# A change to a kernel

A Trainium2 kernel in raw Bass. Each change is traced through the code before it is run; then its result is given, and at the end why.

## The inputs

From the reference program:

~~~python
kernel_name = 'mk_hybrid_d1_jaxref_r8_04bc92'
~~~

The reference program's inputs, by name, type and shape:

~~~text
L0_attn_a_x: float32 [4, 1024, 128]
L0_attn_a_W_q: float32 [128, 64]
L0_attn_a_W_k: float32 [128, 64]
L0_attn_a_W_v: float32 [128, 64]
L0_attn_a_W_o: float32 [64, 128]
L0_attn_b_time_decay: float32 [128]
L0_attn_b_time_mix_k: float32 [128]
L0_attn_b_time_mix_v: float32 [128]
L0_attn_b_time_mix_r: float32 [128]
L0_attn_b_Wk: float32 [128, 128]
L0_attn_b_Wv: float32 [128, 128]
L0_attn_b_Wr: float32 [128, 128]
L0_attn_b_Wo: float32 [128, 128]
L0_ffn_router_W: float32 [128, 8]
L0_ffn_router_b: float32 [8]
L0_ffn_W1: float32 [8, 128, 512]
L0_ffn_b1: float32 [8, 512]
L0_ffn_W2: float32 [8, 512, 128]
L0_ffn_b2: float32 [8, 128]
~~~

## The kernel

This version passes the check below. Parts that the changes do not touch are left out, as marked.

~~~python
from contextlib import ExitStack
import concourse.bass as bass
from concourse import mybir
ALU = mybir.AluOpType
ACT = mybir.ActivationFunctionType
F32 = mybir.dt.float32
BF16 = mybir.dt.bfloat16
I32 = mybir.dt.int32
AX_X = mybir.AxisListType.X
P = 128
GT = 4
EPS = 1e-5
ROUND = 16582912.0
NB = 3
ND = 16
NW = 8
RW = 132
RSTD = P
NMR = P + 1
GATE = P + 2
IDC = P + 3
NOWHERE = 65536
NORM_BATCHES = [[0], [1], [2, 3], [4, 5], [6, 7]]
ROUTE_BATCHES = [[0], [1], [2], [3], [4], [5], [6, 7]]
STAGES = [(3, 9), (5, 8), (6, 22)]
CHOOSE_AT, COUNT_AT, TABLE_AT = 2, 4, 5
def after(eng, sem, n):
    if n > 0:
        eng.wait_ge(sem, n)
def batch_of(batches, g):
    return next(b for b, groups in enumerate(batches) if g in groups)
def batch_ending(batches, g):
    return next((b for b, groups in enumerate(batches) if groups[-1] == g), None)
def hybrid_block(nc, x, w_q, w_k, w_v, w_o, time_decay, mix_v, mix_r, rw_v, rw_r, rw_o,
                 router_w, router_b, w1b, w2, b2, out):
    B, T, D = x.shape
    H = w_q.shape[1]
    E, _, W1C = w1b.shape
    DF = w2.shape[1]
    assert D == P and 2 * H == P
    TOK = B * T
    NT = TOK // P
    NG = NT // GT
    assert T // P // GT == 2
    assert NORM_BATCHES[-1][-1] == ROUTE_BATCHES[-1][-1] == NG - 1
    C = DF // P
    ST = NT + E - 1
    GW = GT * P
    YC = P + 1 + E
    VC = H + E
    KC = VC + H
    LASTB = len(ROUTE_BATCHES) - 1
    LASTG = NG - 1
# ... lines 54 to 57 left out
    CAP = TOK + P
    SPARE = E - 1
    SR = E * CAP + SPARE * P
    x_tok = x.rearrange("b t d -> (b t) d")
    out_tok = out.rearrange("b t d -> (b t) d")
    sorted_rows = [nc.dram_tensor(f"sorted{l}", [SR, RW], F32).ap() for l in range(2)]
    x_mid = nc.dram_tensor("x_mid", [TOK, D], F32).ap()
    x_src = [x_tok, x_mid]
    x_new = [x_mid, out_tok]
    with ExitStack() as ctx:
        def sb(name, shape, dt=F32):
            return ctx.enter_context(nc.sbuf_tensor(name, shape, dt))
        def sem(name):
            return ctx.enter_context(nc.semaphore(name))
        def psum(name, shape):
            return ctx.enter_context(nc.psum_tensor(name, shape, F32))
# ... lines 74 to 83 left out
        before = sb("before", [P, P], BF16)
        ones_bf = sb("ones_bf", [P, P], BF16)
        ones_col = sb("ones_col", [P, 1])
        neg_half = sb("neg_half", [P, 2 * GT])
        unread = sb("unread", [P, 2 * GT])
        rev8 = sb("rev8", [P, E])
# ... lines 90 to 92 left out
        wc = sb("wc", [P, 3 * H + E])
        wo_lo = sb("wo_lo", [H, D])
        woT = sb("woT", [P, H])
        wox = sb("wox", [P, YC])
        vec = sb("vec", [P, 3])
        mix_c = sb("mix_c", [P, 2])
        edec = sb("edec", [P, 1])
        decay = sb("decay", [P, 1])
        rwv = sb("rwv", [P, P])
        rwr = sb("rwr", [P, P])
        rwo = sb("rwo", [P, P])
        rwoT = sb("rwoT", [P, P])
        wx = sb("wx", [P, 2, P])
        wp = sb("wp", [P, 2, P])
        rtb = sb("rtb", [P, E])
        b2b = sb("b2b", [P, E, D])
        w2s = sb("w2s", [P, E, C, D])
        rows = sb("rows", [P, NT, RW])
        stats1 = sb("stats1", [P, NT, 6])
        stats2 = sb("stats2", [P, NT, 6])
        mv1 = sb("mv1", [P, NT, 2])
        mv2 = sb("mv2", [P, NT, 2])
        nmean1 = sb("nmean1", [P, NT])
        nmean2 = sb("nmean2", [P, NT])
        veps1 = sb("veps1", [P, NT])
        veps2 = sb("veps2", [P, NT])
        rstd1 = sb("rstd1", [P, NT])
        std1 = sb("std1", [P, NT])
        nmr1 = sb("nmr1", [P, NT])
        xn = [sb(f"xn{p}", [P, GT, D]) for p in range(2)]
        xnT = [sb(f"xnT{p}", [P, GW]) for p in range(2)]
        x2T = [sb(f"x2T{p}", [P, GW]) for p in range(2)]
        ex = sb("ex", [P, GW])
        rl = sb("rl", [P, GW])
        qk = [sb(f"qk{p}", [P, GW]) for p in range(2)]
        vT = [sb(f"vT{p}", [VC, GW]) for p in range(2)]
        kv = [sb(f"kv{p}", [P, GT, KC]) for p in range(2)]
        zT = [sb(f"zT{p}", [H, GW]) for p in range(2)]
        op = [sb(f"op{p}", [P, GW]) for p in range(2)]
        am = sb("am", [P, GT, P])
        state = [sb(f"state{p}", [H, GT, H]) for p in range(2)]
        dmax = sb("dmax", [P, NT])
        rden = sb("rden", [P, NT])
        sc = [sb(f"sc{p}", [P, 1 + GW]) for p in range(2)]
        sg = sb("sg", [P, GT, D])
        tm = sb("tm", [P, GT, D])
        lold = sb("lold", [P, NT, E])
# ... lines 140 to 167 left out
        pad16 = sb("pad16", [16, P // 16, RW])
        xs = [sb(f"xs{b}", [P, RW]) for b in range(ND)]
        xsn = [sb(f"xsn{b}", [P, D]) for b in range(NB)]
        xsT = [sb(f"xsT{b}", [P, P]) for b in range(NB)]
        w1s = [sb(f"w1s{b}", [P, W1C]) for b in range(NW)]
        hT = [sb(f"hT{b}", [P, C, P]) for b in range(NB)]
        ys = [sb(f"ys{b}", [P, D]) for b in range(ND)]
        s_const = sem("s_const")
# ... lines 176 to 188 left out
        BOTH = "st1 rs1 xn xT xTe st2 rs2 lead oh pos posb place xnew lgs".split()
        AS = {n: sem(f"a_{n}") for n in BOTH + ("qkp vp rel v phi z zq kvT kv scores am upd state o oe y "
                                                "dmax rden lold lnew").split()}
        BS = {n: sem(f"b_{n}") for n in BOTH + "scan mix sig vm x2T x2Te logits lnew".split()}
# ... lines 193 to 206 left out
        s_xsn = sem("s_xsn")
# ... lines 208 to 216 left out
        def stage_of_batch(b):
            return next(s for s, (last, _) in enumerate(STAGES) if b <= last)
        def stage_slots(s):
            first = sum(n for _, n in STAGES[:s])
            return range(first, first + STAGES[s][1])
        def stage_of_slot(i):
            return next(s for s in range(len(STAGES)) if i in stage_slots(s))
        def rows_of_stage(s):
            return GT * sum(len(groups) for b, groups in enumerate(ROUTE_BATCHES) if stage_of_batch(b) == s)
        def tiles(g):
            return slice(g * GT, (g + 1) * GT)
        def span(groups):
            return slice(groups[0] * GT, (groups[-1] + 1) * GT)
        def val(t):
            return rows[:, t, 0:D]
        def column(c, t):
            return rows[:, t, c:c + 1].rearrange("p t o -> p (t o)")
        def per_tile(a, n):
            return a.unsqueeze(2).to_broadcast([P, n, E])
        def dmas(l, i, nbuf):
            return 16 * (l * len(range(i % nbuf, ST, nbuf)) + i // nbuf + 1)
        def ring_total(l, b, nbuf):
            return 16 * l * len(range(b, ST, nbuf))
        def in_16(a):
            return a.rearrange("(p r) w -> p r w", p=16)
        def fill_rows(eng, l, e):
            r = eng.value_load(ends[0:1, e:e + 1], min_val=0, max_val=E * CAP - P)
            eng.dma_start(in_16(sorted_rows[l][bass.ds(r, P), :]), pad16[:]).then_inc(s_fill[l], 16)
        block = ctx.enter_context(nc.Block())
        @block.sync
        def _(sp):
            def load_x(l, g):
                src = x_src[l].rearrange("(n p) d -> p n d", p=P)
                sp.dma_start(rows[:, tiles(g), 0:D], src[:, tiles(g), :]).then_inc(s_x_in[g], 16)
            def load_xs(l, i):
                after(sp, s_sct[i % ND], dmas(l, i, ND) - 16)
                r = sp.value_load(rtab[0:1, i:i + 1], min_val=0, max_val=SR - P)
                sp.dma_start(xs[i % ND][:], sorted_rows[l][bass.ds(r, P), :]).then_inc(s_xs[i % ND], 16)
            for l in range(2):
                load_x(l, 0)
# ... lines 257 to 294 left out
        def _(pool):
            nc.gpsimd.memset(neg_half[:], -0.5)
            nc.gpsimd.memset(ident[:], 0.0)
            nc.gpsimd.memset(center[:], -1.0 / P)
            nc.gpsimd.memset(ones_col[:], 1.0).then_inc(s_memset, 1)
            pool.wait_ge(s_memset, 1)
            nc.gpsimd.affine_select(out=ident[:], in_=ident[:], compare_op=ALU.not_equal, fill=1.0, base=0,
                                    pattern=[[-1, P]], channel_multiplier=1)
            nc.gpsimd.affine_select(out=center[:], in_=center[:], compare_op=ALU.not_equal, fill=1.0 - 1.0 / P,
                                    base=0, pattern=[[-1, P]], channel_multiplier=1).then_inc(s_const, 1)
            def late_constants():
# ... lines 306 to 311 left out
                nc.gpsimd.memset(pad16[:, :, IDC:IDC + 1].bitcast(I32), NOWHERE).then_inc(s_pad, 1)
                pool.wait_ge(s_pad, 1)
                nc.gpsimd.affine_select(out=causal[:], in_=causal[:], compare_op=ALU.is_ge, fill=0.0, base=0,
                                        pattern=[[1, P]], channel_multiplier=-1)
# ... lines 316 to 321 left out
                for s, (_, slots) in enumerate(STAGES):
                    first = stage_slots(s)[0]
                    nc.gpsimd.iota(slot_p[:, first:first + slots], pattern=[[P, slots]], base=0,
                                   channel_multiplier=0, allow_small_or_imprecise_dtypes=True)
                nc.gpsimd.iota(column(IDC, slice(0, NT)).bitcast(I32), pattern=[[P, NT]], base=0,
                               channel_multiplier=1).then_inc(s_const, 1)
            def scales(S, b):
                groups = NORM_BATCHES[b]
                t = span(groups)
                n = GT * len(groups)
                pool.wait_ge(S["st1"], 2 * (groups[-1] + 1))
                if S is BS:
                    nc.gpsimd.tensor_scalar(nmean1[:, t], mv1[:, t, 0], -1.0, None, ALU.mult)
                nc.gpsimd.tensor_scalar(veps1[:, t], mv1[:, t, 1], EPS, None, ALU.add).then_inc(S["rs1"], 1)
                pool.wait_ge(S["rs1"], 3 * b + 1)
                nc.gpsimd.tensor_tensor(rstd1[:, t], veps1[:, t], neg_half[:, 0:n], ALU.pow).then_inc(S["rs1"], 1)
                pool.wait_ge(S["rs1"], 3 * b + 2)
                if S is AS:
                    nc.gpsimd.tensor_tensor(std1[:, t], veps1[:, t], rstd1[:, t], ALU.mult).then_inc(S["rs1"], 1)
                else:
                    nc.gpsimd.tensor_tensor(nmr1[:, t], nmean1[:, t], rstd1[:, t], ALU.mult).then_inc(S["rs1"], 1)
            def row_scales(S, b):
                groups = ROUTE_BATCHES[b]
                t = span(groups)
                n = GT * len(groups)
                pool.wait_ge(S["st2"], 2 * (groups[-1] + 1))
                nc.gpsimd.tensor_scalar(nmean2[:, t], mv2[:, t, 0], -1.0, None, ALU.mult)
                nc.gpsimd.tensor_scalar(veps2[:, t], mv2[:, t, 1], EPS, None, ALU.add).then_inc(S["rs2"], 1)
                pool.wait_ge(S["rs2"], 3 * b + 1)
                nc.gpsimd.tensor_tensor(column(RSTD, t), veps2[:, t], neg_half[:, 0:n], ALU.pow).then_inc(S["rs2"], 1)
                pool.wait_ge(S["rs2"], 3 * b + 2)
                nc.gpsimd.tensor_tensor(column(NMR, t), nmean2[:, t], column(RSTD, t), ALU.mult
                                        ).then_inc(S["rs2"], 1)
            def z_dot_q(g):
                p = g % 2
                pool.wait_ge(AS["z"], g + 1)
                pool.wait_ge(AS["phi"], g + 1)
                after(pool, AS["y"], g - 1)
                nc.gpsimd.tensor_tensor(op[p][0:H, :], zT[p][:], qk[p][0:H, :], ALU.mult).then_inc(AS["zq"], 1)
            def old_logits(g):
                pool.wait_ge(AS["kv"], g + 1)
                pool.wait_ge(AS["rs1"], 3 * (batch_of(NORM_BATCHES, g) + 1))
                nc.gpsimd.tensor_tensor(lold[:, tiles(g)], kv[g % 2][:, :, H:VC], per_tile(std1[:, tiles(g)], GT),
                                        ALU.mult).then_inc(AS["lold"], 1)
            def rows_ready(l, S, g):
                b = batch_of(ROUTE_BATCHES, g)
                pool.wait_ge(S["xnew"], g + 1)
                pool.wait_ge(S["rs2"], 3 * (b + 1))
                pool.wait_ge(s_gate[l], 2 * (b + 1))
                pool.wait_ge(S["place"], b + 1)
            def send_tile(l, t):
                b = batch_of(ROUTE_BATCHES, t // GT)
                pool.indirect_dma_start(sorted_rows[l], bass.IndirectOffsetOnAxis(ap=place[:, t:t + 1], axis=0),
                                        rows[:, t, :], None).then_inc(s_sent[l][stage_of_batch(b)], 16)
            def send(l, S, g, half=None):
                if half != 1:
                    rows_ready(l, S, g)
                for t in range(g * GT + (GT // 2 if half == 1 else 0), (g + 1) * GT - (GT // 2 if half == 0 else 0)):
                    send_tile(l, t)
            def scatter(l, i):
                b = i % ND
                pool.wait_ge(s_ys, l * ST + i + 1)
                pool.indirect_dma_start(x_new[l], bass.IndirectOffsetOnAxis(ap=xs[b][:, IDC:IDC + 1].bitcast(I32),
                                                                            axis=0),
                                        ys[b][:], None, bounds_check=TOK - 1, oob_is_err=False
                                        ).then_inc(s_sct[b], 16)
            def experts(l):
                for i in range(ST):
                    scatter(l, i)
                    if i == COUNT_AT - 1:
                        for g in ROUTE_BATCHES[LASTB]:
                            send(l, (AS, BS)[l], g)
            def first_indirect():
                pool.indirect_dma_start(x_new[0], bass.IndirectOffsetOnAxis(ap=pad[:, IDC:IDC + 1].bitcast(I32), axis=0),
                                        pad[:, 0:P], None, bounds_check=TOK - 1, oob_is_err=False
                                        ).then_inc(s_sent[0][0], 16)
            scales(AS, 0)
# ... lines 399 to 402 left out
            for k in range(NG + 1):
                if k == 2:
                    scales(AS, len(NORM_BATCHES) - 1)
                if (b := batch_ending(ROUTE_BATCHES, k - 3)) is not None:
                    row_scales(AS, b)
                if 0 <= k - 1 < NG:
# ... lines 409 to 420 left out
            for k in range(NG + 1):
                if k == 1:
                    scales(BS, 3)
                    scales(BS, 4)
                if (b := batch_ending(ROUTE_BATCHES, k - 2)) is not None:
                    row_scales(BS, b)
                if k - 3 >= 0:
# ... lines 428 to 431 left out
        def _(act):
# ... lines 433 to 436 left out
            def fetch_table(function):
                act.wait_ge(s_memset, 1)
                nc.scalar.activation(unread[:], neg_half[:], function)
            def norm(S, g):
                p = g % 2
                b = batch_of(NORM_BATCHES, g)
                act.wait_ge(S["rs1"], 3 * b + (2 if S is AS else 3))
                after(act, S["xT"], g - 1)
                for j in range(GT):
# ... lines 446 to 452 left out
            def evac_xT(S, g, read):
                act.wait_ge(S["xT"], g + 1)
                after(act, S[read], g - 1)
                nc.scalar.copy(xnT[g % 2][:], bank[0][:]).then_inc(S["xTe"], 1)
            def lexp(l, S, b):
                t = span(ROUTE_BATCHES[b])
                act.wait_ge(S["lead"], b + 1)
                nc.scalar.activation(le[:, t], ld[:, t], ACT.Exp).then_inc(s_le[l], 1)
            def phi_parts(g):
                act.wait_ge(AS["qkp"], g + 1)
                after(act, AS["phi"], g)
                nc.scalar.activation(ex[:], bank[1][:], ACT.Exp)
                nc.scalar.activation(rl[:], bank[1][:], ACT.Relu).then_inc(AS["rel"], 1)
            def evac_v(g):
                act.wait_ge(AS["vp"], g + 1)
                after(act, AS["kvT"], g - 1)
                nc.scalar.copy(vT[g % 2][:], bank[2][0:VC, :]).then_inc(AS["v"], 1)
            def evac_kv(g):
                act.wait_ge(AS["kvT"], g + 1)
                after(act, AS["o"], g - 1)
                after(act, AS["lold"], g - 1)
                nc.scalar.copy(kv[g % 2][:, :, VC:KC], bank[1][:, 0:GT * H].rearrange("p (j c) -> p j c", j=GT))
                nc.scalar.copy(kv[g % 2][:, :, 0:VC], bank[3][:, 0:GT * VC].rearrange("p (j c) -> p j c", j=GT)
                               ).then_inc(AS["kv"], 1)
            def evac_o(g):
                act.wait_ge(AS["o"], g + 1)
                after(act, AS["y"], g - 1)
                nc.scalar.copy(op[g % 2][H:P, :], bank[5][H:P, :]).then_inc(AS["oe"], 1)
            def output_weights():
                act.wait_ge(s_wc_pe, 2)
                nc.scalar.copy(woT[:], bank[3][:, 0:H]).then_inc(s_wc_act, 1)
                act.wait_ge(s_wc_pe, 3)
                nc.scalar.copy(wox[H:P, D + 1:YC], bank[3][H:P, H:H + E]).then_inc(s_wc_act, 1)
            def load_w1(l, i):
                after(act, s_rA, l * ST + i - NW + 1)
                after(act, s_rD, l * ST + i - NW + 1)
                act.wait_ge(s_etab[l], 2 * (stage_of_slot(i) + 1))
                e = act.value_load(etab[0:1, i:i + 1], min_val=0, max_val=E - 1)
                act.dma_start(w1s[i % NW][:], w1b[bass.ds(e, 1)].rearrange("o d f -> (o d) f")
                              ).then_inc(s_w1[i % NW], 16)
# ... lines 493 to 510 left out
            def gates_of_mix(g):
                act.wait_ge(BS["mix"], g + 1)
                after(act, BS["vm"], g)
                src = mix_pair[g % 2][:].rearrange("t b (j w d) -> t b j w d", j=2, w=2)
                for i in range(2):
                    last = nc.scalar.activation(sg[:, 2 * i:2 * i + 2], src[:, i, :, 1], ACT.Tanh, scale=0.5)
                last.then_inc(BS["sig"], 1)
            def evac_x2T(g):
                act.wait_ge(BS["x2T"], g + 1)
                after(act, BS["logits"], g - 1)
                nc.scalar.copy(x2T[g % 2][:], bank[3][:]).then_inc(BS["x2Te"], 1)
            def mix_slot(k):
# ... lines 523 to 531 left out
                if 0 <= k - 1 < NG:
                    evac_x2T(k - 1)
                if (b := batch_ending(ROUTE_BATCHES, k - 2)) is not None and b < LASTB:
                    lexp(1, BS, b)
            def experts(l):
                def evac_xs(i):
                    act.wait_ge(s_xsT, l * ST + i + 1)
                    after(act, s_hD, l * ST + i - NB + 1)
                    nc.scalar.copy(xsT[i % NB][:], bank[i % 2][:, 0:P]).then_inc(s_xsTe, 1)
                def relu(i):
                    act.wait_ge(s_hA, l * ST + i + 1)
                    after(act, s_ye, l * ST + i - NB + 1)
                    for c in range(C // 2):
                        last = nc.scalar.activation(hT[i % NB][:, c], bank[2 + i % 2][:, c * P:(c + 1) * P], ACT.Relu,
                                                    bias=w1s[i % NW][:, DF + c:DF + c + 1])
                    last.then_inc(s_rA, 1)
# ... lines 548 to 567 left out
            for k in range(NG + 1):
                attn_slot(k)
                if k == 0:
                    output_weights()
                if k == 1:
                    act.wait_ge(s_wmix, 16 * 6)
                    nc.scalar.activation(edec[:], vec[:, 0:1], ACT.Exp).then_inc(s_decay, 1)
                    act.wait_ge(s_decay, 1)
                    nc.scalar.activation(decay[:], edec[:], ACT.Exp, scale=-1.0).then_inc(s_decay, 1)
            experts(0)
            norm(BS, 0)
            evac_xT(BS, 0, "mix")
            norm(BS, 1)
            for k in range(NG + 1):
                mix_slot(k)
            experts(1)
        @block.vector
        def _(dve):
            def moments(S, w, g):
                done = S[("st1", "st2")[w - 1]]
                stats = (stats1, stats2)[w - 1]
                mv = (mv1, mv2)[w - 1]
                for t in range(g * GT, (g + 1) * GT):
                    last = nc.vector.bn_stats(stats[:, t], val(t))
                last.then_inc(done, 1)
                dve.wait_ge(done, 2 * g + 1)
                for t in range(g * GT, (g + 1) * GT):
                    last = nc.vector.bn_aggr(mv[:, t], stats[:, t])
                last.then_inc(done, 1)
            def first_moments(l, g):
                dve.wait_ge(s_x_in[g], 16 * (l + 1))
                moments((AS, BS)[l], 1, g)
            def choose(l, S, b, half=None):
                t = span(ROUTE_BATCHES[b])
                n = GT * len(ROUTE_BATCHES[b])
                steps = 5 if l == 0 else 4
                done = [steps * b + (3 if l == 0 else 2) * (half == 1)]
                def step(ins):
                    done[0] += 1
                    ins.then_inc(s_route[l], 1)
                    dve.wait_ge(s_route[l], done[0])
                rev = rev8[:].unsqueeze(1).to_broadcast([P, n, E])
                if half != 1:
                    logits_of(l, S, b, t, n, step)
                if half != 0:
                    argmax_of(S, b, t, n, rev, step)
            def logits_of(l, S, b, t, n, step):
                dve.wait_ge(S["rs2"], 3 * b + 2)
                if l == 0:
                    dve.wait_ge(AS["lold"], ROUTE_BATCHES[b][-1] + 1)
                    step(nc.vector.tensor_tensor(lsum[:, t], lnew[:, t], lold[:, t], ALU.add))
                    sums = lsum[:, t]
                elif b == LASTB:
                    dve.wait_ge(S["lnew"], 1)
                    sums = lnew[:, t]
                else:
                    dve.wait_ge(S["logits"], ROUTE_BATCHES[b][-1] + 1)
                    sums = bank[6][:, 0:n * E].rearrange("p (j e) -> p j e", e=E)
                nc.vector.tensor_tensor(ls[:, t], sums, per_tile(column(RSTD, t), n), ALU.mult
                                        ).then_inc(S["lgs"], 1)
                dve.wait_ge(S["lgs"], b + 1)
                step(nc.vector.tensor_tensor(lg[:, t], ls[:, t], rtb[:].unsqueeze(1).to_broadcast([P, n, E]),
                                             ALU.add))
                step(nc.vector.tensor_reduce(mx[:, t], lg[:, t], AX_X, ALU.max))
            def argmax_of(S, b, t, n, rev, step):
                nc.vector.tensor_tensor(ld[:, t], lg[:, t], per_tile(mx[:, t], n), ALU.subtract
                                        ).then_inc(S["lead"], 1)
                dve.wait_ge(S["lead"], b + 1)
                step(nc.vector.scalar_tensor_tensor(out=rv[:, t], in0=ld[:, t], scalar=0.0, in1=rev,
                                                    op0=ALU.is_equal, op1=ALU.mult))
                step(nc.vector.tensor_reduce(top[:, t], rv[:, t], AX_X, ALU.max))
                nc.vector.tensor_tensor(oh[:, t], rev, per_tile(top[:, t], n), ALU.is_equal).then_inc(S["oh"], 1)
            def placed(l, S, b):
                t = span(ROUTE_BATCHES[b])
                n = GT * len(ROUTE_BATCHES[b])
                counts = bank[6][:, P:] if b == LASTB else (bank[2], bank[7])[l]
                dve.wait_ge(S["pos"], b + 1)
                so_far = cap8[:] if b == 0 else posb[b - 1][:, GT * len(ROUTE_BATCHES[b - 1])]
                nc.vector.tensor_tensor(posb[b][:], counts[:, 0:(n + 1) * E].rearrange("p (j e) -> p j e", e=E),
                                        so_far.unsqueeze(1).to_broadcast([P, n + 1, E]), ALU.add
                                        ).then_inc(S["posb"], 1)
                dve.wait_ge(S["posb"], 2 * b + 1)
                nc.vector.tensor_tensor(pick[:, t], posb[b][:, 0:n], oh[:, t], ALU.mult).then_inc(S["posb"], 1)
                dve.wait_ge(s_le[l], b + 1)
                nc.vector.tensor_reduce(sm[:, t], le[:, t], AX_X, ALU.add).then_inc(s_gate[l], 1)
                dve.wait_ge(S["posb"], 2 * b + 2)
                with nc.allow_low_precision(reason="whole numbers below 2**24"):
                    nc.vector.tensor_reduce(place[:, t], pick[:, t], AX_X, ALU.add).then_inc(S["place"], 1)
                dve.wait_ge(s_gate[l], 2 * b + 1)
                nc.vector.reciprocal(column(GATE, t), sm[:, t]).then_inc(s_gate[l], 1)
                if b == LASTB:
                    nc.vector.tensor_copy(ends[:], posb[b][0:1, n]).then_inc(s_ends[l], 1)
            outs = pair6[:, :, 0:2 * YC].rearrange("p b (j c) -> p b j c", c=YC)
            def by_bank(a):
                return a.rearrange("p (b j) -> p b j", b=2)
            def denominators(g):
                t = tiles(g)
                dve.wait_ge(AS["y"], g + 1)
                nc.vector.tensor_scalar(by_bank(dmax[:, t]), outs[:, :, :, D], 1e-6, None, ALU.max
                                        ).then_inc(AS["dmax"], 1)
                dve.wait_ge(AS["dmax"], g + 1)
                nc.vector.reciprocal(rden[:, t], dmax[:, t]).then_inc(AS["rden"], 1)
            def add_attention(g):
                t = tiles(g)
                dve.wait_ge(AS["rden"], g + 1)
                nc.vector.tensor_tensor(lnew[:, t].rearrange("p (b j) e -> p b j e", b=2), outs[:, :, :, D + 1:YC],
                                        by_bank(rden[:, t]).unsqueeze(3).to_broadcast([P, 2, 2, E]), ALU.mult
                                        ).then_inc(AS["lnew"], 1)
                for j in range(GT):
                    v = val(g * GT + j)
                    last = nc.vector.scalar_tensor_tensor(out=v, in0=outs[:, j // 2, j % 2, 0:D],
                                                          scalar=rden[:, g * GT + j:g * GT + j + 1], in1=v,
                                                          op0=ALU.mult, op1=ALU.add)
                last.then_inc(AS["xnew"], 1)
            def mask_scores(g):
                dve.wait_ge(AS["scores"], g + 1)
                after(dve, AS["o"], g)
                nc.vector.tensor_tensor(am[:], bank[4][:].rearrange("p (j t) -> p j t", j=GT),
                                        causal[:].unsqueeze(1).to_broadcast([P, GT, P]), ALU.mult).then_inc(AS["am"], 1)
            def add_state(g):
                n = GT if g % 2 == 0 else GT - 1
                dve.wait_ge(AS["upd"], g + 1)
                upd = bank[5][0:H, 0:H * n].rearrange("v (j k) -> v j k", j=n)
                if g % 2 == 0:
                    nc.vector.tensor_copy(state[0][:], upd).then_inc(AS["state"], 1)
                else:
                    dve.wait_ge(AS["state"], g)
                    nc.vector.tensor_tensor(state[1][:, 0:n], upd, state[0][:, GT - 1:GT].to_broadcast([H, n, H]),
                                            ALU.add).then_inc(AS["state"], 1)
            def phi(g):
                dve.wait_ge(AS["rel"], g + 1)
                after(dve, AS["o"], g - 1)
                after(dve, AS["zq"], g - 1)
                nc.vector.scalar_tensor_tensor(out=qk[g % 2][:], in0=ex[:], scalar=1.0, in1=rl[:],
                                               op0=ALU.min, op1=ALU.add).then_inc(AS["phi"], 1)
            def scan_z(g):
                p = g % 2
                dve.wait_ge(AS["phi"], g + 1)
                after(dve, AS["z"], g)
                nc.vector.tensor_tensor_scan(zT[p][:], ones_col[H:P, 0:1].to_broadcast([H, GW]), qk[p][H:P, :],
                                             0.0 if p == 0 else zT[0][:, GW - 1:GW], ALU.mult, ALU.add
                                             ).then_inc(AS["z"], 1)
# ... lines 710 to 737 left out
            def scan_mix(g):
                p = g % 2
                dve.wait_ge(BS["xTe"], g + 1)
                after(dve, BS["mix"], g - 1)
                after(dve, BS["scan"], g)
                if p == 1:
                    nc.vector.tensor_copy(sc[1][:, 0:1], sc[0][:, GW:GW + 1])
                nc.vector.tensor_tensor_scan(sc[p][:, 1:1 + GW], decay[:, 0:1].to_broadcast([P, GW]), xnT[p][:],
                                             0.0 if p == 0 else sc[0][:, GW:GW + 1], ALU.mult, ALU.add
                                             ).then_inc(BS["scan"], 1)
            def add_mix(g):
                dve.wait_ge(BS["sig"], g + 1)
                after(dve, BS["xnew"], g)
                src = mix_pair[g % 2][:].rearrange("t b (j w d) -> t b j w d", j=2, w=2)
                for i in range(2):
                    last = nc.vector.scalar_tensor_tensor(out=tm[:, 2 * i:2 * i + 2], in0=sg[:, 2 * i:2 * i + 2],
                                                          scalar=1.0, in1=src[:, i, :, 0], op0=ALU.add, op1=ALU.mult)
                last.then_inc(BS["vm"], 1)
                dve.wait_ge(BS["vm"], g + 1)
                v = rows[:, tiles(g), 0:D]
                nc.vector.tensor_tensor(v, v, tm[:], ALU.add).then_inc(BS["xnew"], 1)
            def mix_slot(k):
                if 0 <= k - 1 < NG:
# ... lines 761 to 777 left out
            def keep_logits():
                t = span(ROUTE_BATCHES[LASTB])
                dve.wait_ge(BS["logits"], NG)
                nc.vector.tensor_copy(lnew[:, t], bank[6][:, 0:GT * len(ROUTE_BATCHES[LASTB]) * E].rearrange(
                    "p (j e) -> p j e", e=E)).then_inc(BS["lnew"], 1)
            def slot_table(l, s, parts=(0, 1, 2)):
# ... lines 784 to 788 left out
                def step(ins):
                    n[0] += 1
                    ins.then_inc(s_table[l], 1)
                    dve.wait_ge(s_table[l], n[0])
                def per_slot(a):
                    return a.unsqueeze(1).to_broadcast([1, count, E])
                so_far = posb[b][0:1, GT * len(ROUTE_BATCHES[b])]
                jumps = jump[:, s, 2 if s > 0 else 0]
                if 0 in parts:
                    step(nc.vector.tensor_tensor(tot[:, s], so_far, cap8[0:1, :], ALU.subtract))
                    half = (P - 1) / 2 / P
                    step(nc.vector.tensor_scalar(ntile[:, s, 0], tot[:, s], 1.0 / P, half if final else -half,
                                                 ALU.mult, ALU.add))
                    step(nc.vector.tensor_scalar(ntile[:, s, 1], ntile[:, s, 0], ROUND, -ROUND, ALU.add, ALU.add))
                    step(nc.vector.scalar_tensor_tensor(out=left[:, s], in0=ntile[:, s, 1], scalar=float(P),
                                                        in1=gone[:, s, 0:E], op0=ALU.mult, op1=ALU.subtract))
                    step(nc.vector.tensor_tensor_scan(cumt[:, s], ones_col[0:1, 0:1].to_broadcast([1, E]), left[:, s], 0.0,
                                                      ALU.mult, ALU.add))
                if 1 in parts:
                    nc.vector.tensor_tensor(past[:, i], slot_p[:, i].unsqueeze(2).to_broadcast([1, count, E]),
                                            per_slot(cumt[:, s]), ALU.is_ge)
                    if s > 0:
                        nc.vector.tensor_tensor(jump[:, s, 1], gone[:, s, 1:E + 1], gone[:, s, 0:E], ALU.subtract)
                    step(nc.vector.tensor_scalar(jump[:, s, 0], left[:, s], -1.0, float(CAP), ALU.mult, ALU.add))
                    with nc.allow_low_precision(reason="whole numbers below 2**24"):
                        nc.vector.tensor_reduce(etab[:, i], past[:, i, 0:E - 1], AX_X, ALU.add).then_inc(s_etab[l], 1)
                    if s > 0:
                        step(nc.vector.tensor_tensor(jump[:, s, 2], jump[:, s, 0], jump[:, s, 1], ALU.add))
                if 2 in parts:
                    if not final:
                        nc.vector.tensor_tensor(taken[:, s, 0], left[:, s], cumt[:, s], ALU.subtract)
                    step(nc.vector.tensor_tensor(prod[:, i], past[:, i], per_slot(jumps), ALU.mult))
                    step(nc.vector.tensor_reduce(skip[:, i], prod[:, i], AX_X, ALU.add))
                    nc.vector.scalar_tensor_tensor(out=rtab[:, i], in0=skip[:, i], scalar=gone[:, s, 0:1],
                                                   in1=slot_p[:, i], op0=ALU.add, op1=ALU.add).then_inc(s_etab[l], 1)
                    if not final:
                        step(nc.vector.tensor_scalar(taken[:, s, 1], taken[:, s, 0], float(P * count), 0.0, ALU.add,
                                                     ALU.max))
                        if s == 0:
                            nc.vector.tensor_tensor(gone[:, 1, 0:E], taken[:, s, 1], left[:, s], ALU.min
                                                    ).then_inc(s_gone[l], 1)
                        else:
                            step(nc.vector.tensor_tensor(taken[:, s, 2], taken[:, s, 1], left[:, s], ALU.min))
                            nc.vector.tensor_tensor(gone[:, s + 1, 0:E], taken[:, s, 2], gone[:, s, 0:E], ALU.add
                                                    ).then_inc(s_gone[l], 1)
                        dve.wait_ge(s_gone[l], s + 1)
            def mix_weights(part):
                dve.wait_ge(s_setup_pe, part + 1)
                if part == 0:
                    nc.vector.tensor_copy(rwoT[:], bank[7][:, 0:P]).then_inc(s_setup_dve, 1)
                    nc.vector.tensor_scalar(mix_c[:], vec[:, 1:3], -1.0, 1.0, ALU.mult, ALU.add
                                            ).then_inc(s_setup_dve, 1)
                    return
                dve.wait_ge(s_setup_dve, 2)
                for w in range(2):
                    src = (bank[6][:, 0:P], bank[7][:, P:2 * P])[w]
                    share = (0.5, 1.0)[w]
                    nc.vector.tensor_scalar(wx[:, w], src, vec[:, 1 + w:2 + w], share, ALU.mult, ALU.mult)
                    last = nc.vector.tensor_scalar(wp[:, w], src, mix_c[:, w:w + 1], share, ALU.mult, ALU.mult)
                last.then_inc(s_setup_dve, 1)
            def experts(l):
                def norm_rows(i):
                    b = i % ND
                    dve.wait_ge(s_xs[b], dmas(l, i, ND))
                    after(dve, s_xsT, l * ST + i - NB + 1)
                    nc.vector.tensor_scalar(xsn[i % NB][:], xs[b][:, 0:D], xs[b][:, RSTD:RSTD + 1],
                                            xs[b][:, NMR:NMR + 1], ALU.mult, ALU.add).then_inc(s_xsn, 1)
                def hidden(i):
                    b = i % ND
                    e = dve.value_load(etab[0:1, i:i + 1], min_val=0, max_val=E - 1)
                    dve.wait_ge(s_xsn, l * ST + i + 1)
                    nc.vector.scalar_tensor_tensor(out=xs[b][:, 0:D],
                                                   in0=b2b[:, bass.ds(e, 1), :].rearrange("p o d -> p (o d)"),
                                                   scalar=xs[b][:, GATE:GATE + 1], in1=xs[b][:, 0:D],
                                                   op0=ALU.mult, op1=ALU.add).then_inc(s_pre, 1)
                    dve.wait_ge(s_hD, l * ST + i + 1)
                    after(dve, s_ye, l * ST + i - NB + 1)
                    for c in range(C // 2, C):
                        f = (c - C // 2) * P
                        last = nc.vector.tensor_scalar(hT[i % NB][:, c], bank[4 + i % 2][:, f:f + P],
                                                       w1s[i % NW][:, DF + c:DF + c + 1], 0.0, ALU.add,
                                                       ALU.max)
                    last.then_inc(s_rD, 1)
                def add_y(i):
                    b = i % ND
                    dve.wait_ge(s_ye, l * ST + i + 1)
                    dve.wait_ge(s_pre, l * ST + i + 1)
                    after(dve, s_sct[b], dmas(l, i, ND) - 16)
                    nc.vector.scalar_tensor_tensor(out=ys[b][:], in0=bank[6 + i % 2][:, 0:P],
                                                   scalar=xs[b][:, GATE:GATE + 1], in1=xs[b][:, 0:D],
                                                   op0=ALU.mult, op1=ALU.add).then_inc(s_ys, 1)
                S = (AS, BS)[l]
                final = len(STAGES) - 1
# ... lines 882 to 930 left out
        def _(pe):
            def weights():
                pe.wait_ge(s_const, 1)
                pe.wait_ge(s_wattn, 16 * 4)
                nc.tensor.matmul(bank[1][:, 0:3 * H + E], center[:], wraw[:], start=True, stop=True
                                 ).then_inc(s_wc_pe, 1)
            def output_weights():
                pe.wait_ge(s_wo, 16 * 2)
                nc.tensor.transpose(bank[3][:, 0:H], wo_lo[:], ident[0:H, 0:H]).then_inc(s_wc_pe, 1)
                pe.wait_ge(s_wc_act, 2)
                nc.tensor.matmul(bank[3][H:P, H:H + E], woT[:], wc[:, 3 * H:3 * H + E], start=True, stop=True
                                 ).then_inc(s_wc_pe, 1)
            def transpose_x(S, g):
                pe.wait_ge(S["xn"], g + 1)
                after(pe, S["xTe"], g)
                for j in range(GT):
                    last = nc.tensor.transpose(bank[0][:, j * P:(j + 1) * P], xn[g % 2][:, j], ident[:])
                last.then_inc(S["xT"], 1)
            def count(S, b, to):
                t = span(ROUTE_BATCHES[b])
                n = GT * len(ROUTE_BATCHES[b])
                pe.wait_ge(S["oh"], b + 1)
                after(pe, S["posb"], 2 * b - 1)
                nc.tensor.matmul(to[:, 0:n * E], before[:], oh[:, t].rearrange("p j e -> p (j e)"), start=True,
                                 stop=False, skip_group_check=True)
                for j in range(n):
                    o = oh[:, t.start + j:t.start + j + 1].to_broadcast([P, n - j, E])
                    last = nc.tensor.matmul(to[:, E * (j + 1):E * (n + 1)].rearrange("p (i e) -> p i e", e=E),
                                            ones_bf[:], o, start=False, stop=(j == n - 1), skip_group_check=True)
                last.then_inc(S["pos"], 1)
            def project_qk(g):
                pe.wait_ge(AS["xTe"], g + 1)
                if g == 0:
                    pe.wait_ge(s_wc_act, 1)
                after(pe, AS["rel"], g)
                after(pe, AS["kv"], g - 1)
                nc.tensor.matmul(bank[1][:], wc[:, 0:2 * H], xnT[g % 2][:], start=True, stop=True
                                 ).then_inc(AS["qkp"], 1)
            def project_v(g):
                after(pe, AS["v"], g)
                counted = [b for b, groups in enumerate(ROUTE_BATCHES) if groups[-1] + 4 <= g]
                after(pe, AS["posb"], 2 * len(counted) - 1)
                nc.tensor.matmul(bank[2][0:VC, :], wc[:, 2 * H:3 * H + E], xnT[g % 2][:], start=True, stop=True
                                 ).then_inc(AS["vp"], 1)
            def score(g):
                p = g % 2
                pe.wait_ge(AS["phi"], g + 1)
                pe.wait_ge(AS["v"], g + 1)
                after(pe, AS["am"], g)
                for j in range(GT):
                    t = slice(j * P, (j + 1) * P)
                    last = nc.tensor.matmul(bank[4][:, t], vT[p][0:H, t], qk[p][0:H, t], start=True, stop=True)
                last.then_inc(AS["scores"], 1)
# ... lines 984 to 996 left out
            def updates(g):
                p = g % 2
                n = GT if p == 0 else GT - 1
                pe.wait_ge(AS["kv"], g + 1)
                after(pe, AS["state"], g)
                for j in range(n):
                    last = nc.tensor.matmul(bank[5][0:H, H * j:H * n].rearrange("v (i k) -> v i k", k=H),
                                            kv[p][:, j, 0:H], kv[p][:, j:j + 1, VC:KC].to_broadcast([P, n - j, H]),
                                            start=(j == 0), stop=(j == n - 1))
                last.then_inc(AS["upd"], 1)
            def read_intra(g):
                p = g % 2
                pe.wait_ge(AS["am"], g + 1)
                after(pe, AS["oe"], g)
                for j in range(GT):
                    t = slice(j * P, (j + 1) * P)
                    nc.tensor.matmul(bank[5][H:P, t], kv[p][:, j, VC:KC], am[:, j], start=(j == 0), stop=False,
                                     skip_group_check=True)
            def read_inter(g):
                p = g % 2
                pe.wait_ge(AS["state"], g + 1)
                for j in range(GT):
                    if p == 0 and j == 0:
                        continue
                    t = slice(j * P, (j + 1) * P)
                    before_t = state[p][:, j - 1] if j > 0 else state[0][:, GT - 1]
                    last = nc.tensor.matmul(bank[5][H:P, t], before_t, qk[p][0:H, t], start=False,
                                            stop=(j == GT - 1), skip_group_check=True)
                last.then_inc(AS["o"], 1)
# ... lines 1026 to 1060 left out
            def mix(g):
                p = g % 2
                pe.wait_ge(BS["scan"], g + 1)
                pe.wait_ge(BS["xTe"], g + 1)
                after(pe, BS["vm"], g - 1)
                for j in range(GT):
                    t = slice(j * P, (j + 1) * P)
                    o = mix_pair[p][:, j // 2, 2 * P * (j % 2):2 * P * (j % 2 + 1)]
                    nc.tensor.matmul(o, xnT[p][:, t], wx[:].rearrange("p w d -> p (w d)"), start=True, stop=False)
                    last = nc.tensor.matmul(o, sc[p][:, t], wp[:].rearrange("p w d -> p (w d)"), start=False,
                                            stop=True)
                last.then_inc(BS["mix"], 1)
            def transpose_x2(g):
                pe.wait_ge(BS["xnew"], g + 1)
                after(pe, BS["x2Te"], g)
                for j in range(GT):
                    last = nc.tensor.transpose(bank[3][:, j * P:(j + 1) * P], val(g * GT + j), ident[:])
                last.then_inc(BS["x2T"], 1)
            def logits(g):
                b = batch_of(ROUTE_BATCHES, g)
                first = (g - ROUTE_BATCHES[b][0]) * GT
                pe.wait_ge(BS["x2Te"], g + 1)
                after(pe, BS["lgs"], b)
                for j in range(GT):
                    last = nc.tensor.matmul(bank[6][:, E * (first + j):E * (first + j + 1)],
                                            x2T[g % 2][:, j * P:(j + 1) * P], wc[:, 3 * H:3 * H + E],
                                            start=True, stop=True)
                last.then_inc(BS["logits"], 1)
            def mix_slot(k):
                if k + 1 < NG:
                    transpose_x(BS, k + 1)
                if (b := batch_ending(ROUTE_BATCHES, k - 3)) is not None and b < LASTB:
                    count(BS, b, bank[7])
                if 0 <= k - 2 < NG:
                    logits(k - 2)
                if k < NG:
                    mix(k)
                if 0 <= k - 1 < LASTG:
                    transpose_x2(k - 1)
            def setup_transposes():
                pe.wait_ge(s_wmix, 16 * 6)
                nc.tensor.transpose(bank[7][:, 0:P], rwo[:], ident[:])
                nc.tensor.transpose(bank[7][:, P:2 * P], rwr[:], ident[:]).then_inc(s_setup_pe, 1)
            def setup_product():
                pe.wait_ge(s_setup_dve, 1)
                nc.tensor.matmul(bank[6][:, 0:P], rwv[:], rwoT[:], start=True, stop=True).then_inc(s_setup_pe, 1)
            def experts(l):
                S = (AS, BS)[l]
                def turn(i):
                    pe.wait_ge(s_xsn, l * ST + i + 1)
                    after(pe, s_xsTe, l * ST + i - 1)
                    nc.tensor.transpose(bank[i % 2][:, 0:P], xsn[i % NB][:], ident[:]).then_inc(s_xsT, 1)
                def first(i):
                    pe.wait_ge(s_xsTe, l * ST + i + 1)
                    pe.wait_ge(s_w1[i % NW], dmas(l, i, NW))
                    for half, ready, used in ((0, s_hA, s_rA), (1, s_hD, s_rD)):
                        after(pe, used, l * ST + i - 1)
                        for c in range(C // 2):
                            f = (half * (C // 2) + c) * P
                            mm = nc.tensor.matmul(bank[2 + 2 * half + i % 2][:, c * P:(c + 1) * P],
                                                  w1s[i % NW][:, f:f + P], xsT[i % NB][:], start=True, stop=True)
                        mm.then_inc(ready, 1)
# ... lines 1123 to 1158 left out
            def keep_clock(n):
                for _ in range(n):
                    nc.tensor.matmul(bank[0][:], ident[:], w2s[:, 0].rearrange("f c d -> f (c d)"), start=True, stop=True)
# ... lines 1162 to 1183 left out
_INS = ['L0_attn_a_x', 'L0_attn_a_W_q', 'L0_attn_a_W_k', 'L0_attn_a_W_v', 'L0_attn_a_W_o',
# ... lines 1185 to 1187 left out
def kernel(**inputs):
# ... lines 1189 to 1197 left out
    for name in _INS:
        a = _np.ascontiguousarray(inputs[name])
        arrays[f"in_{name}"] = a
        args.append(nc.dram_tensor(f"in_{name}", a.shape, _mybir.dt.from_np(a.dtype), kind="ExternalInput").ap())
    out = nc.dram_tensor("out", inputs['L0_attn_a_x'].shape, _mybir.dt.float32, kind="ExternalOutput").ap()
# ... lines 1203 to 1206 left out
~~~

## The check

Each version is built for the chip and then run in the instruction-level simulator with its race detector on. The run must end, and the outputs must be finite and agree with the reference within bounds. A version can fail by a data race, a semaphore race, a deadlock, NaN or inf, wrong values, a read of memory that it has not written, or a refusal by the build. The simulator fills memory that was never written with NaN and refuses most reads of bytes that still belong to an earlier tile.

## Change 1, to the kernel above

~~~diff
--- before.py
+++ after.py
@@ -16,7 +16,7 @@
 NW = 8
 RW = 132
 RSTD = P
-NMR = P + 1
+MEAN = P + 1
 GATE = P + 2
 IDC = P + 3
 NOWHERE = 65536
@@ -111,11 +111,8 @@
         stats1 = sb("stats1", [P, NT, 6])
         stats2 = sb("stats2", [P, NT, 6])
         mv1 = sb("mv1", [P, NT, 2])
-        mv2 = sb("mv2", [P, NT, 2])
         nmean1 = sb("nmean1", [P, NT])
-        nmean2 = sb("nmean2", [P, NT])
         veps1 = sb("veps1", [P, NT])
-        veps2 = sb("veps2", [P, NT])
         rstd1 = sb("rstd1", [P, NT])
         std1 = sb("std1", [P, NT])
         nmr1 = sb("nmr1", [P, NT])
@@ -345,13 +342,8 @@
                 t = span(groups)
                 n = GT * len(groups)
                 pool.wait_ge(S["st2"], 2 * (groups[-1] + 1))
-                nc.gpsimd.tensor_scalar(nmean2[:, t], mv2[:, t, 0], -1.0, None, ALU.mult)
-                nc.gpsimd.tensor_scalar(veps2[:, t], mv2[:, t, 1], EPS, None, ALU.add).then_inc(S["rs2"], 1)
-                pool.wait_ge(S["rs2"], 3 * b + 1)
-                nc.gpsimd.tensor_tensor(column(RSTD, t), veps2[:, t], neg_half[:, 0:n], ALU.pow).then_inc(S["rs2"], 1)
-                pool.wait_ge(S["rs2"], 3 * b + 2)
-                nc.gpsimd.tensor_tensor(column(NMR, t), nmean2[:, t], column(RSTD, t), ALU.mult
-                                        ).then_inc(S["rs2"], 1)
+                nc.gpsimd.scalar_tensor_tensor(out=column(RSTD, t), in0=column(GATE, t), scalar=EPS,
+                                               in1=neg_half[:, 0:n], op0=ALU.add, op1=ALU.pow).then_inc(S["rs2"], 1)
             def z_dot_q(g):
                 p = g % 2
                 pool.wait_ge(AS["z"], g + 1)
@@ -366,7 +358,7 @@
             def rows_ready(l, S, g):
                 b = batch_of(ROUTE_BATCHES, g)
                 pool.wait_ge(S["xnew"], g + 1)
-                pool.wait_ge(S["rs2"], 3 * (b + 1))
+                pool.wait_ge(S["rs2"], b + 1)
                 pool.wait_ge(s_gate[l], 2 * (b + 1))
                 pool.wait_ge(S["place"], b + 1)
             def send_tile(l, t):
@@ -586,13 +578,13 @@
             def moments(S, w, g):
                 done = S[("st1", "st2")[w - 1]]
                 stats = (stats1, stats2)[w - 1]
-                mv = (mv1, mv2)[w - 1]
                 for t in range(g * GT, (g + 1) * GT):
                     last = nc.vector.bn_stats(stats[:, t], val(t))
                 last.then_inc(done, 1)
                 dve.wait_ge(done, 2 * g + 1)
                 for t in range(g * GT, (g + 1) * GT):
-                    last = nc.vector.bn_aggr(mv[:, t], stats[:, t])
+                    to = mv1[:, t] if w == 1 else rows[:, t, MEAN:MEAN + 2]
+                    last = nc.vector.bn_aggr(to, stats[:, t])
                 last.then_inc(done, 1)
             def first_moments(l, g):
                 dve.wait_ge(s_x_in[g], 16 * (l + 1))
@@ -612,7 +604,7 @@
                 if half != 0:
                     argmax_of(S, b, t, n, rev, step)
             def logits_of(l, S, b, t, n, step):
-                dve.wait_ge(S["rs2"], 3 * b + 2)
+                dve.wait_ge(S["rs2"], b + 1)
                 if l == 0:
                     dve.wait_ge(AS["lold"], ROUTE_BATCHES[b][-1] + 1)
                     step(nc.vector.tensor_tensor(lsum[:, t], lnew[:, t], lold[:, t], ALU.add))
@@ -851,8 +843,8 @@
                     b = i % ND
                     dve.wait_ge(s_xs[b], dmas(l, i, ND))
                     after(dve, s_xsT, l * ST + i - NB + 1)
-                    nc.vector.tensor_scalar(xsn[i % NB][:], xs[b][:, 0:D], xs[b][:, RSTD:RSTD + 1],
-                                            xs[b][:, NMR:NMR + 1], ALU.mult, ALU.add).then_inc(s_xsn, 1)
+                    nc.vector.tensor_scalar(xsn[i % NB][:], xs[b][:, 0:D], xs[b][:, MEAN:MEAN + 1],
+                                            xs[b][:, RSTD:RSTD + 1], ALU.subtract, ALU.mult).then_inc(s_xsn, 1)
                 def hidden(i):
                     b = i % ND
                     e = dve.value_load(etab[0:1, i:i + 1], min_val=0, max_val=E - 1)
~~~

### Trace

1. The hunks, in order.
 - The constant `NMR = P + 1` becomes `MEAN = P + 1`. Column 129 of each 132-wide row changes meaning.
 - `mv2`, `nmean2` and `veps2` are removed, so SBUF shrinks.
 - `row_scales` goes from four Pool instructions with three increments of `S["rs2"]` per batch to one `scalar_tensor_tensor` with one increment. It reads column GATE (130) and `neg_half`, and writes column RSTD (128).
 - `rows_ready` waits for `rs2` at `b + 1`.
 - In `moments`, with `w == 2`, `bn_aggr` writes `rows[:, t, 129:131]`.
 - `logits_of` waits for `rs2` at `b + 1`.
 - `norm_rows` uses MEAN and RSTD with subtract, then mult.

2. Names. The printed code used `NMR` in `row_scales` and `norm_rows`, and both uses are replaced. `mv2`, `nmean2` and `veps2` were used in `row_scales` and `moments`, and all those uses are gone. `mv1`, `nmean1` and `veps1` stay for `scales`. No printed line keeps an old name. The left-out parts of `attn_slot`, `mix_slot` and `experts` are not visible.

3. Width and order of the `bn_aggr` output. `mv1[:, t]` is [P, 2], and `rows[:, t, 129:131]` is also [P, 2], fp32, contiguous. `scales` reads `mv1[:, t, 0]` as the mean (it is negated into `nmean1`) and `mv1[:, t, 1]` as the variance (EPS is added). So column 129 receives the mean and column 130 the variance. IDC is column 131: does the pair spill into it? The slice ends before 131, so the token ids written by `iota` survive. `val(t)` covers columns 0 to 127, so transposes and adds touch other bytes.

4. Arithmetic of the new Pool instruction. `in0=column(GATE, t)`, `scalar=EPS`, `op0=ALU.add`, then `op1=ALU.pow` with `in1` equal to -0.5 gives (var + eps)^(-0.5). For batch 0, t covers tiles 0 to 3 and n = 4, so the shapes are [P,4], [P,4] and [P,4]. For batch 6 (groups 6 and 7), t covers tiles 24 to 31 and n = 8; `neg_half` is [P, 2*GT] = [P, 8], which fits. No operand is in PSUM, so the rule that GpSimd cannot access it is kept. A column with a step of 132 elements is already a Pool output in the old `ALU.pow` line, so the pattern itself is an ordinary one. `pow` on Pool is used by `scales`. Is the fused form accepted on Pool? The printed code issues `scalar_tensor_tensor` only from the Vector engine, and the Trainium skill does not say whether Pool takes it. Nothing shown refutes it; it remains a residual risk.

5. Does Pool read the variance after it is written? `moments` puts an increment on its last `bn_stats`, taking st2 to 2g+1, waits for that, and puts the second on its last `bn_aggr`, taking st2 to 2g+2. Pool waits `S["st2"]` at `2 * (groups[-1] + 1)`: batch 0 needs 2, batch 3 needs 8, batch 6 needs 16. Those are the values after the `bn_aggr` of groups 0, 3 and 7. The Vector queue is strict FIFO, so the last tile's increment covers the earlier tiles. For the two-group batch, 16 also covers group 6.

6. The GATE column now has two lives. Can `nc.vector.reciprocal(column(GATE, t), sm[:, t])` overwrite the variance before Pool has read it? `placed(b)` waits `S["pos"]`, whose matmuls wait `S["oh"]`, which is produced in `argmax_of`, after the same batch's `logits_of`. That one executed `dve.wait_ge(S["rs2"], b + 1)`, met only when Pool's instruction of batch b has completed its read and its RSTD write. The write-after-read is therefore closed. In the other direction, can a later `bn_aggr` destroy a finished gate? Each group's tiles get one second-moment pass per layer, and that pass precedes its batch's st2 wait, so it precedes the gate too.

7. Semaphore arithmetic. `rs2` is now incremented once per batch, by Pool only: 1 after batch 0, 4 after batch 3, 7 after batch 6. `logits_of` asks for 1, 4 and 7, and `rows_ready` asks for the same. The old value `3b + 2` marked RSTD as written, and `b + 1` marks the same event now. Two inner Pool waits went away; they ordered `veps2` and RSTD for Pool's own next instruction. No next instruction now consumes RSTD in `row_scales`. The AS and BS copies are separate semaphores, so layer 1 starts from zero. Whether another `rs2` wait stands in an unprinted line cannot be seen; no printed one is stale.

8. Do the sends see all columns? `send_tile` copies `rows[:, t, :]` by a DMA issued from Pool. RSTD is covered by the `rs2` wait, GATE by `s_gate[l]` at `2 * (b + 1)`, and values by `xnew`. MEAN has no wait of its own in `rows_ready`: is it ordered? Pool itself waited st2 in `row_scales` for that batch, and the `rs2` value awaited follows that wait, so the `bn_aggr` write precedes the DMA. The gate wait, also a later Vector event, covers it again.

9. Layer 1 against layer 0's sends. Vector now writes columns 129 and 130 in layer 1 through `bn_aggr`, earlier than the reciprocal used to write column 130. Could a layer 0 send still be reading the row? `first_moments` waits `s_x_in[g]` at 32, a load of `x_mid` into the same rows' columns 0:D. That load needs layer 0's scatters, and each scatter follows rows fetched from `sorted_rows[0]`, which follow the sends. The SP waits that tie this down lie in left-out lines, but the load itself would overwrite columns 0:D that the same sends read, so it carries the same need. The layer 1 second moments come after `xnew` of that load, later still.

10. The consumer. `tensor_scalar(..., xs[MEAN], xs[RSTD], ALU.subtract, ALU.mult)` gives (x - mean) * rstd, equal to the former x * rstd - mean * rstd. Both pointer scalars are [P, 1] fp32, meeting the Trainium skill's VectorE rule that two such scalars share a dtype. `s_xs[b]` guards the fetch, and columns 128 to 130 arrive in it. `hidden` overwrites only columns 0:D of `xs[b]`, after `s_xsn`. Padding rows have their contents set partly in left-out `late_constants`; their IDC is `NOWHERE`, which the bounds check in `scatter` drops.

11. Router logits. `logits_of` multiplies by `column(RSTD, t)` only. The weights `wc` were built through `center`, so no mean is needed there, and the removal of the negated mean times RSTD product affects no printed router line.

12. Weighing. No race, stale count or wrong formula is met. The riskiest new access is Vector's reciprocal over the variance in GATE, closed by `dve.wait_ge(S["rs2"], b + 1)` in `logits_of`. The remaining doubt is whether the fused instruction builds on Pool, with an unseen `rs2` wait behind it. The forecast is a pass.

Verdict before the run: it passes the check (chance of passing: 77 in 100).

### Result

The version was refused by the build.

~~~text
ValueError: I-1605: Engine Pool is invalid for TensorScalarPtr instruction. Must be DVE. A scalar_tensor_tensor runs only on the Vector engine (DVE), and the compiler refuses the program. Use nc.vector.scalar_tensor_tensor
  line 1195, in kernel: hybrid_block(nc, *args, out)
  line 291, in hybrid_block: @block.gpsimd
  line 399, in _: row_scales(AS, b)
  line 345, in row_scales: nc.gpsimd.scalar_tensor_tensor(out=column(RSTD, t), in0=column(GATE, t), scalar=EPS,
~~~

## Trying a fix

The build stops with I-1605 at line 345: Pool cannot issue the `scalar_tensor_tensor` in `row_scales`, which runs only on the Vector engine. Step 4 left this open as a doubt. The change set it off by fusing `ALU.add` and `ALU.pow` into that form; no other printed Pool line uses it. A repair can compute (variance + EPS) to the power -0.5 in forms that Pool already issues in `scales`: `tensor_scalar`, then `tensor_tensor`. Column RSTD can hold the sum, so `veps2` stays removed. The second instruction needs a wait on the first. `rs2` then rises by two per batch, so RSTD is ready at 2b + 2, the count that `logits_of` and `rows_ready` must await. Staying on Pool leaves the Vector queue unchanged.

~~~diff
--- before.py
+++ after.py
@@ -343,6 +343,8 @@
                 n = GT * len(groups)
                 pool.wait_ge(S["st2"], 2 * (groups[-1] + 1))
-                nc.gpsimd.scalar_tensor_tensor(out=column(RSTD, t), in0=column(GATE, t), scalar=EPS,
-                                               in1=neg_half[:, 0:n], op0=ALU.add, op1=ALU.pow).then_inc(S["rs2"], 1)
+                nc.gpsimd.tensor_scalar(column(RSTD, t), column(GATE, t), EPS, None, ALU.add).then_inc(S["rs2"], 1)
+                pool.wait_ge(S["rs2"], 2 * b + 1)
+                nc.gpsimd.tensor_tensor(column(RSTD, t), column(RSTD, t), neg_half[:, 0:n], ALU.pow
+                                        ).then_inc(S["rs2"], 1)
             def z_dot_q(g):
                 p = g % 2
@@ -359,5 +361,5 @@
                 b = batch_of(ROUTE_BATCHES, g)
                 pool.wait_ge(S["xnew"], g + 1)
-                pool.wait_ge(S["rs2"], b + 1)
+                pool.wait_ge(S["rs2"], 2 * (b + 1))
                 pool.wait_ge(s_gate[l], 2 * (b + 1))
                 pool.wait_ge(S["place"], b + 1)
@@ -605,5 +607,5 @@
                     argmax_of(S, b, t, n, rev, step)
             def logits_of(l, S, b, t, n, step):
-                dve.wait_ge(S["rs2"], b + 1)
+                dve.wait_ge(S["rs2"], 2 * b + 2)
                 if l == 0:
                     dve.wait_ge(AS["lold"], ROUTE_BATCHES[b][-1] + 1)
~~~

Both new instructions use Pool forms printed in `scales`, so I-1605 should go. The wait at 2b + 1 orders the sum before the in-place power, and 2b + 2 keeps the reciprocal behind Pool's read of GATE. No SBUF is added. The risks are an `rs2` wait in a left-out line and a fault in the `bn_aggr` write to columns 129 and 130 that the build refusal hid. Neither looks likely, so a pass is expected. Chance of passing: 88 in 100.

The patched version passed the check.

The run confirms that the build accepts the two Pool instructions and that `rs2` counts of two per batch hold in the check; the patched version was not run on a chip. The patch cures the fault. It gives up the single fused instruction and the single `rs2` increment per batch, but keeps `mv2`, `nmean2` and `veps2` removed and the mean and variance in the row.

## Why change 1 failed

The engine alone decides this case: a `scalar_tensor_tensor` belongs to the Vector engine, whatever its operand shapes, memories and semaphore counts. The rule comes from the build's message. Before the change, `row_scales` kept to it by issuing the addition as `nc.gpsimd.tensor_scalar` and the power as `nc.gpsimd.tensor_tensor`, with a wait between them.

On a chip. The build refuses this version, so no program exists and nothing reaches a chip.

The trace in hindsight. Step 4 went wrong. It asked the right question, "Is the fused form accepted on Pool?", observed that the printed code issues `scalar_tensor_tensor` only from Vector, and closed with "Nothing shown refutes it; it remains a residual risk". Legality was thus assumed for want of a refutation, and step 12 forecast a pass over it.

The printed code gave a warning though not the rule: every printed Pool arithmetic line before the change is `tensor_scalar` or `tensor_tensor`, and `scales` and the old `row_scales` spell add and `pow` as two instructions with a semaphore wait between. Support for `pow` in `tensor_tensor` says nothing about a different instruction.

The runs showed no second fault. Step 7's count of one `rs2` increment per batch was right for the refused version; the patched version has two, and its `pow` consumes the sum held in RSTD, so it needs the wait between them.

To carry over. When a change fuses two Pool instructions into a `scalar_tensor_tensor`, check that this instruction itself is allowed on Pool; that its two operations each run there in other forms does not show it.
